# A change to a kernel

A Trainium2 kernel in raw Bass. Each change is traced through the code before it is run; then its result is given, and at the end why.

## The inputs

The reference program's inputs, by name, type and shape:

~~~text
L0_attn_x: float32 [16, 256, 128]
L0_attn_a_log: float32 [128, 16]
L0_attn_b: float32 [128, 16]
L0_attn_c: float32 [128, 16]
L0_attn_dt_w: float32 [128, 128]
L0_attn_dt_b: float32 [128]
L0_attn_conv_w: float32 [128, 1, 3]
L0_attn_conv_b: float32 [128]
L0_ffn_ln_g: float32 [128]
L0_ffn_ln_b: float32 [128]
L0_ffn_Wq: float32 [128, 1024]
L0_ffn_Wk: float32 [128, 1024]
L0_ffn_Wv: float32 [128, 1024]
L0_ffn_q_scale: float32 [16, 1, 64]
L0_ffn_k_scale: float32 [16, 1, 64]
L0_ffn_Wo: float32 [1024, 128]
L0_ffn_gate_w: float32 [128, 8]
L0_ffn_gate_b: float32 [8]
L0_ffn_w1: float32 [8, 128, 512]
L0_ffn_b1: float32 [8, 512]
L0_ffn_w2: float32 [8, 512, 128]
L0_ffn_b2: float32 [8, 128]
~~~

## The kernel

This version passes the check below. Parts that the changes do not touch are left out, as marked.

~~~python
from contextlib import ExitStack
import numpy as np
import concourse.bass as bass
from concourse import mybir
from concourse.alu_op_type import AluOpType as ALU
F32 = mybir.dt.float32
F16 = mybir.dt.float16
BF16 = mybir.dt.bfloat16
ACT = mybir.ActivationFunctionType
AX = mybir.AxisListType
NSEQ, SEQ, D = 16, 256, 128
P = 128
T = SEQ // P
H, DH = 16, 64
NP = H // 2
HD = H * DH
NE, FF = 8, 512
FC = FF // P
DS = 16
NJ = 4 * T
NL = NP
VW = DH + 2
WS = 64.0
LN_EPS, L2_EPS = 1e-5, 1e-12
QK_SCALE = 10.0
DT_MIN, DT_MAX = 0.001, 0.1
MASKED = -1e9
LAST = NSEQ - 1
KG = 14
KN = 8
KO, KOA = 19, 2
KE = 9
KC = 5
def build(nc, x, a_log, b, c, dt_w, dt_b, conv_w, conv_b, ln_g, ln_b, Wq, Wk, Wv, q_scale, k_scale,
          Wo, gate_w, gate_b, w1, b1, w2, b2, out):
    ctx = ExitStack()
    with ctx:
        def sb(name, shape, dt=F32):
            return ctx.enter_context(nc.sbuf_tensor(name, shape, dt))
        def sem(name):
            return ctx.enter_context(nc.semaphore(name))
# ... lines 42 to 105 left out
        P32 = sb("P32", [P, 3, 2, 2 * SEQ])
        rr = sb("rr", [P, 2, 2 * T])
        On = sb("On", [P, 2, T, 2 * DH])
        OT = sb("OT", [P, NP, SEQ])
# ... lines 110 to 136 left out
        est = sb("est", [P, T, 6])
        emv = sb("emv", [P, T, 2])
        eve = sb("eve", [P, T])
        er = sb("er", [P, T])
        e1 = sb("e1", [P, T, D])
        e2 = sb("e2", [P, T, D])
        xy = sb("xy", [P, T, D])
        fin = sb("fin", [P, T, D])
        xres = sb("xres", [P, T, D])
        xb = sb("xb", [P, T, D])
        W1COLS = NE // 2 * FF
        W32 = raw[:, 0:6, :].rearrange("p a n -> p (a n)")
        W132 = hid[:, :, :, :].rearrange("p r c n -> p (r c n)")
        sel32 = P32[:, :, :, :].rearrange("p r a n -> p (r a n)")[:, 0:8 * P].rearrange("p (h k) -> p h k", h=8)
        S2 = ctx.enter_context(nc.psum_tensor("S2", [P, 2, 512], F32))
        O2 = ctx.enter_context(nc.psum_tensor("O2", [P, 2, 512], F32))
        O = [O2[:, n, :] for n in range(2)]
        J = [ctx.enter_context(nc.psum_tensor(f"J{n}", [P, 512], F32)) for n in range(2)]
        U = [ctx.enter_context(nc.psum_tensor(f"U{n}", [P, 512], F32)) for n in range(2)]
        names = """d_small d_cols d_wq d_wk d_wv d_w1 d_w2 d_wo x_loaded xres_loaded fin_free
            const_pool const_vec w_high w_low w1_high w1_low setup_tr setup_vec setup_act
            n_const g_vec g_root g_tr
            qk_ready qk_raw qk_sum n_vec n_act unit t_ready t_hi t_lo v_ready v_done
            m_ready mx_done mt_ready mt_done
            st_ready ex_done sel_done pv_done rr_done on_done ot_ready ot_done
# ... lines 162 to 176 left out
        def tiles(ap):
            return ap.rearrange("(t p) d -> p t d", p=P)
        def bodies(prologue, body, tail):
            prologue()
            for i in range(NSEQ):
                body(i, older=i >= 2, old=i >= 1, new=i < LAST, newer=i < LAST - 1)
            tail()
        def from_one(eng, semaphore, value):
            if not isinstance(value, int) or value > 0:
                eng.wait_ge(semaphore, value)
        def chunk(t, kind, half):
            return 4 * half + 2 * t + kind
        def v_bank(s, j):
            return (J if s > 0 else U)[j % 2]
        def max_bank(s, p):
            return O2 if s == 0 and p % 2 == 1 else S2
        def gates_of(s):
            return gate_last if s == LAST else gate
        def sum_of(s):
            return acc_last if s == LAST else acc
        def split_h2(s):
            return (hTh, hTl) if s == LAST else (h2h, h2l)
        def z2_bank(s):
            return J[0][:, 0:SEQ] if s == LAST else U[0][:, 0:SEQ]
        def logits_bank(s):
            return J[0][:, SEQ:SEQ + T * NE] if s == LAST else U[1][:, 0:T * NE]
        def gate_bank(s):
            return J[1] if s == LAST else O[1]
        def y_bank(s):
            return S2[:, 1, 0:SEQ] if s == LAST else U[1][:, 0:SEQ]
        TURN_AT = {0: 0, 1: 2, 3: 4, 4: 6}
        MAX_AT = {1 + p: (p,) for p in range(NP)}
        block = ctx.enter_context(nc.Block())
        @block.sync
        def _(sp):
            def load_x(s):
                if not isinstance(s, int) or s > 0:
                    sp.wait_ge(g_vec, (s - 1) * KG + 10)
                sp.dma_start(xin[:, :, :], tiles(x[s])).then_inc(x_loaded, 16)
            def load_xres(s):
                if not isinstance(s, int) or s > 0:
                    sp.wait_ge(xb_done, s)
                sp.dma_start(xres[:, :, :], tiles(x[s])).then_inc(xres_loaded, 16)
            def store_out(s):
                sp.wait_ge(e_vec, (s + 1) * KE)
                sp.dma_start(tiles(out[s]), fin[:, :, :]).then_inc(fin_free, 16)
            def load_w1(half):
                if half == 1:
                    sp.wait_ge(w1_low, 1)
                e0 = half * NE // 2
                sp.dma_start(W132.rearrange("p (e f) -> p e f", e=NE // 2),
                             w1[e0:e0 + NE // 2].rearrange("e p f -> p e f")).then_inc(d_w1, 16)
            def prologue():
                load_x(0)
                sp.dma_start(W32[:, 0:HD], Wq).then_inc(d_wq, 16)
                sp.dma_start(W32[:, HD:2 * HD], Wk).then_inc(d_wk, 16)
                sp.dma_start(W32[:, 2 * HD:3 * HD], Wv).then_inc(d_wv, 16)
                sp.dma_start(qsr[:, :], q_scale.rearrange("(p a) o d -> p (a o d)", a=2)).then_inc(d_small, 16)
                sp.dma_start(ksr[:, :], k_scale.rearrange("(p a) o d -> p (a o d)", a=2)).then_inc(d_small, 16)
                load_x(1)
                for dst, src in ((al, a_log), (bs, b), (cs, c), (gws, gate_w), (b2s, b2)):
                    sp.dma_start(dst[:, :], src).then_inc(d_small, 16)
                sp.dma_start(grow[:, :], ln_g.partition_broadcast(P)).then_inc(d_small, 16)
                sp.dma_start(brow[:, :], ln_b.partition_broadcast(P)).then_inc(d_small, 16)
                sp.dma_start(gbrow[:, :], gate_b.partition_broadcast(P)).then_inc(d_small, 16)
                sp.dma_start(w2s[:, :, :].rearrange("p (e c) n -> p e c n", e=NE),
                             w2.rearrange("e (c p) n -> p e c n", p=P)).then_inc(d_w2, 16)
                sp.dma_start(wos[:, :, :], Wo.rearrange("(c p) n -> p c n", p=P)).then_inc(d_wo, 16)
                load_xres(0)
                load_w1(0)
            def body(i, older, old, new, newer):
                if newer:
                    load_x(i + 2)
                if not old:
                    load_w1(1)
                if old:
                    load_xres(i)
                if older:
                    store_out(i - 2)
            def tail():
                store_out(LAST - 1)
                store_out(LAST)
                sp.wait_ge(fin_free, 16 * (NSEQ + 1))
            bodies(prologue, body, tail)
        @block.tensor
        def _(pe):
            mm, tr = nc.tensor.matmul, nc.tensor.transpose
            def turn(s):
                pe.wait_ge(g_vec, s * KG + 10)
                if not isinstance(s, int) or s > 0:
                    pe.wait_ge(t_lo, s * NL - 1)
                for t in range(T):
                    tr(J[0][:, t * P:(t + 1) * P], xn[:, t, :], ident[:, :])
                for t in range(T):
                    last = tr(J[0][:, SEQ + t * P:SEQ + (t + 1) * P], z[:, t, :], ident[:, :])
                last.then_inc(g_tr, 1)
            def split(dst, t, w0, ready):
                hi, lo = hTh[:, t * P:(t + 1) * P], hTl[:, t * P:(t + 1) * P]
                mm(dst, hi, wh[:, w0:w0 + 512], start=True, stop=False)
                mm(dst, lo, wh[:, w0:w0 + 512], start=False, stop=False)
                mm(dst, hi, wl[:, w0:w0 + 512], start=False, stop=True).then_inc(ready, 1)
# ... lines 278 to 287 left out
            def project_v(s, j):
                if j >= 2:
                    pe.wait_ge(v_done, s * 2 * T + j - 1)
                elif s > 0:
                    pe.wait_ge(qk_raw, (s + 1) * NJ - 1 + j)
                t, w = divmod(j, 2)
                split(v_bank(s, j)[:, :], t, 2 * HD + w * 512, v_ready)
            def turn_qk(s, n):
# ... lines 296 to 298 left out
                if n < 2 and s > 0:
                    pe.wait_ge(v_done, s * 2 * T + 3 + n)
                elif n < 2:
                    pe.wait_ge(qk_raw, NJ - 1 + n)
                else:
                    pe.wait_ge(t_lo, s * NL + n - 1)
                for a in range(2):
                    c0 = ((2 * quarter + a) % 4) * P
                    for t in range(T):
                        last = tr(J[n % 2][:, (a * T + t) * P:(a * T + t + 1) * P],
                                  raw[:, chunk(t, kind, half), c0:c0 + P], ident[:, :])
                last.then_inc(t_ready, 1)
            def scores_for_max(s, p):
                pe.wait_ge(t_hi, s * NL + 2 * (p // 2) + 2)
# ... lines 313 to 325 left out
                for a in range(2):
                    for c0 in (0, 2 * P):
                        last = mm(bank[:, a, c0:c0 + P], identb[:, :], maskb[:, :], start=False, stop=True,
                                  skip_group_check=True)
                last.then_inc(m_ready, 1)
            def turn_max(s, g):
                pe.wait_ge(mx_done, s * 2 * NP + NP * (g + 1))
                if g == 0:
                    if not isinstance(s, int) or s < LAST:
                        pe.wait_ge(g_vec, (s + 1) * KG + 12)
                    else:
                        pe.wait_ge(t_lo, (s + 1) * NL - 1)
                else:
                    pe.wait_ge(tanh_done, s + 1)
                for t in range(T):
                    last = tr(J[g][:, t * P:(t + 1) * P],
                              mxn[:, t, g, :], ident[:, :])
                last.then_inc(mt_ready, 1)
            def scores(s, p):
                if p == 0:
                    pe.wait_ge(t_lo, (s + 1) * NL)
                    pe.wait_ge(mx_done, (s + 1) * 2 * NP)
                    pe.wait_ge(mt_done, 2 * s + 1)
                else:
                    pe.wait_ge(ex_done, s * NP + p)
                if p == NP // 2:
                    pe.wait_ge(mt_done, 2 * s + 2)
                g, hh = divmod(2 * p, 8)
                for kb in range(T):
                    for n in range(4):
                        for a in range(2):
                            r, q = slice(a * DH, (a + 1) * DH), slice(kb * P, SEQ)
                            keys = (sel[r, hh + a, :], KTh[r, p, kb * P:(kb + 1) * P],
                                    KTh[r, p, kb * P:(kb + 1) * P], KTl[r, p, kb * P:(kb + 1) * P])[n]
                            queries = (mT[r, g, q], QTh[r, p, q], QTl[r, p, q], QTh[r, p, q])[n]
                            last = mm(S2[:, a, kb * SEQ:kb * P + SEQ], keys, queries,
                                      start=(n == 0), stop=(n == 3), skip_group_check=True)
                last.then_inc(st_ready, 1)
            def weigh(s, p, before):
                pe.wait_ge(sel_done, s * NP + p + 1)
                if p == 0:
                    pe.wait_ge(v_done, (s + 1) * 2 * T)
                if p < 2 and before:
                    pe.wait_ge(acc_done, (s - 1) * NE * T - 2 * (1 - p))
                from_one(pe, ot_done, s * NP + p - 1)
                for t in range(T):
                    for a in range(2):
                        dst = O[p % 2][:, (2 * t + a) * VW:(2 * t + a + 1) * VW]
                        for kb in range(t + 1):
                            c0 = kb * SEQ + (t - kb) * P
                            last = mm(dst, P32[:, p % 3, a, c0:c0 + P], Vx[:, kb, 2 * p + a, :],
                                      start=(kb == 0), stop=(kb == t))
                last.then_inc(pv_done, 1)
            def turn_o(s, p):
                pe.wait_ge(on_done, s * NP + p + 1)
                for t in range(T):
                    last = tr(O[p % 2][:, t * P:(t + 1) * P], On[:, p % 2, t, :], ident[:, :])
                last.then_inc(ot_ready, 1)
            def output(s):
                pe.wait_ge(ot_done, (s + 1) * NP)
                pe.wait_ge(ex_done, (s + 1) * NP)
                for t in range(T):
                    for m in range(HD // P):
                        last = mm(S2[:, 0, t * P:(t + 1) * P], OT[:, m, t * P:(t + 1) * P],
                                  wos[:, m, :], start=(m == 0), stop=(m == HD // P - 1))
                last.then_inc(wo_ready, 1)
            def turn_y(s):
                pe.wait_ge(y_done, (s + 1) * DS)
                if s < LAST:
                    from_one(pe, gelu_done, s * NE * FC)
                for t in range(T):
                    last = tr(y_bank(s)[:, t * P:(t + 1) * P], y[:, s % 2, t * P:(t + 1) * P], ident[:, :])
                last.then_inc(y_tr, 1)
            def turn_z2(s):
                pe.wait_ge(o_vec, s * KO + 7)
                if s < LAST:
                    from_one(pe, gelu_done, s * NE * FC)
                else:
                    pe.wait_ge(mt_done, 2 * s + 1)
                for t in range(T):
                    last = tr(z2_bank(s)[:, t * P:(t + 1) * P], z2[:, t, :], ident[:, :])
                last.then_inc(o_tr, 1)
            def gate_logits(s):
                pe.wait_ge(o_vec, s * KO + 8)
                if s < LAST:
                    pe.wait_ge(xy_done, s + 1)
                for t in range(T):
                    last = mm(logits_bank(s)[:, t * NE:(t + 1) * NE], h2T[:, t * P:(t + 1) * P], gws[:, :],
                              start=True, stop=True)
                last.then_inc(o_gate, 1)
            def turn_gate(s, weighed):
                pe.wait_ge(o_vec, s * KO + 17)
                if s < LAST:
                    pe.wait_ge(ot_done, weighed)
                else:
                    pe.wait_ge(mt_done, 2 * s + 2)
                for t in range(T):
                    last = tr(gate_bank(s)[:, t * P:(t + 1) * P], gates_of(s)[:, t, :], ident[:, :])
                last.then_inc(o_gT, 1)
            def gated_b2(s):
                pe.wait_ge(o_vec, s * KO + 18)
                for t in range(T):
                    last = mm(gate_bank(s)[:, SEQ + t * P:SEQ + (t + 1) * P], gateT[0:NE, t * P:(t + 1) * P], b2s[:, :],
                              start=True, stop=True)
                last.then_inc(o_b2, 1)
            def expert_up(s, e):
                hi, lo = split_h2(s)
                for q in (2 * e, 2 * e + 1):
                    if q == 0:
                        pe.wait_ge(o_vec, s * KO + 10)
                    elif q == 1:
                        pe.wait_ge(o_vec, s * KO + 11)
                    if q >= 2 or s == LAST:
                        pe.wait_ge(gelu_done, s * NE * FC + 2 * (q - 1))
                    for m in range(2):
                        f = (2 * q + m) * P
                        dst = U[q % 2][:, m * SEQ:(m + 1) * SEQ]
                        mm(dst, w1h[:, f:f + P], hi[:, :], start=True, stop=False)
                        mm(dst, w1h[:, f:f + P], lo[:, :], start=False, stop=False)
                        last = mm(dst, w1l[:, f:f + P], hi[:, :], start=False, stop=True)
                    last.then_inc(w1_ready, 1)
            def expert_down(s, e, weighed):
                pe.wait_ge(gelu_done, s * NE * FC + FC * (e + 1))
                if s == LAST:
                    pe.wait_ge(acc_done, s * NE * T + T * (e - 1))
                elif e == 0:
                    pe.wait_ge(ot_done, weighed - 1)
                elif e == 1:
                    pe.wait_ge(o_vec, (s + 1) * KO)
                else:
                    pe.wait_ge(acc_done, s * NE * T + T * (e - 1))
                for t in range(T):
                    for m in range(FC):
                        last = mm(O[e % 2][:, t * P:(t + 1) * P], hid[:, e % 2, m, t * P:(t + 1) * P],
                                  w2s[:, e * FC + m, :], start=(m == 0), stop=(m == FC - 1))
                last.then_inc(w2_ready, 1)
            def step_sizes(s):
                pe.wait_ge(c_vec, s * KC + 3)
                pe.wait_ge(t_lo, (s + 1) * NL)
                mm(J[1][:, 0:SEQ], dtwT[:, :], xf[:, :], start=True, stop=True).then_inc(dt_ready, 1)
            def prologue():
                pe.wait_ge(const_vec, 3)
                turn(0)
                pe.wait_ge(w_low, 2)
                for j in range(NJ):
                    project(0, j)
                    if j == 3:
                        pe.wait_ge(d_cols, 16 * 7)
                        tr(U[1][:, 0:D], dtw[:, :], ident[:, :])
                        pe.wait_ge(setup_vec, 1)
                        tr(U[1][:, D:D + NE * FC], b1r[:, :], ident[0:NE * FC, 0:NE * FC])
                        tr(U[1][:, D + NE * FC:D + NE * FC + NP], wcr[:, :], ident[0:NP, 0:NP]
                           ).then_inc(setup_tr, 1)
                pe.wait_ge(w_low, 3)
                pe.wait_ge(setup_vec, 2)
                project_v(0, 0)
                project_v(0, 1)
                for n in range(NL):
                    turn_qk(0, n)
                    if n % 2 == 1:
                        scores_for_max(0, n - 1)
                        scores_for_max(0, n)
                    if n == 3:
                        project_v(0, 2)
                        project_v(0, 3)
                turn(1)
                step_sizes(0)
                turn_max(0, 0)
                pe.wait_ge(d_w2, 16)
                pe.wait_ge(d_wo, 16)
            def body(i, older, old, new, newer):
                for k in range(NP + 2):
                    if k < NP:
                        scores(i, k)
                    if k == 0:
                        turn_max(i, 1)
                    if new and k < NP:
                        project(i + 1, k)
                    if 1 <= k <= NP:
                        weigh(i, k - 1, older)
                    if new and k >= NP:
                        project_v(i + 1, 2 * (k - NP))
                        project_v(i + 1, 2 * (k - NP) + 1)
                    if old and k == 0:
                        turn_y(i - 1)
                    if old and k == 3:
                        turn_z2(i - 1)
                    if old and k == 5:
                        gate_logits(i - 1)
                    if k >= 2:
                        turn_o(i, k - 2)
                    if old and k == 9:
                        expert_up(i - 1, 0)
                for m in range(NE + 2):
                    if new and m in TURN_AT:
                        turn_qk(i + 1, TURN_AT[m])
                        turn_qk(i + 1, TURN_AT[m] + 1)
                    if m == 0:
                        output(i)
                    if old and m == 1:
                        turn_gate(i - 1, (i + 1) * NP)
                    if new:
                        for p in MAX_AT.get(m, ()):
                            scores_for_max(i + 1, p)
                    if old and 1 <= m < NE:
                        expert_up(i - 1, m)
                    if old and m == 1:
                        gated_b2(i - 1)
                    if not new and m == 4:
                        turn_z2(i)
                    if not new and m == 5:
                        gate_logits(i)
                    if not new and m == 8:
                        turn_gate(i, 0)
                        expert_up(i, 0)
                    if new and m == 8:
                        turn_max(i + 1, 0)
                    if old and 1 <= m <= NE:
                        expert_down(i - 1, m - 1, (i + 1) * NP)
                    if not new and m == 8:
                        gated_b2(i)
                    if newer and m == 6:
                        turn(i + 2)
                    if new and m == 7:
                        step_sizes(i + 1)
                    if not old and m == NE + 1:
                        pe.wait_ge(w1_low, 2)
            def tail():
                for e in range(1, NE + 1):
                    if e < NE:
                        expert_up(LAST, e)
                    expert_down(LAST, e - 1, 0)
                    if e == 2:
                        turn_y(LAST)
            bodies(prologue, body, tail)
        @block.scalar
        def _(act):
            fn = nc.scalar.activation
            def with_exp_and_ln():
                nc.scalar.preload_act_table_set("natural_log_exp_and_others")
            def with_gelu_and_tanh():
                nc.scalar.preload_act_table_set("gelu_apprx_tanh_and_others")
            def inverse_root(semaphore, at, src, ln, dst, eps):
                fn(ln, src, ACT.Ln, bias=eps).then_inc(semaphore, 1)
                act.wait_ge(semaphore, at + 1)
                fn(dst, ln, ACT.Exp, scale=-0.5).then_inc(semaphore, 1)
            def copy_raw(s, j):
                act.wait_ge(qk_ready, s * NJ + j + 1)
                fn(raw[:, j, :], J[j % 2][:, :], ACT.Copy)
                from_one(act, qk_sum, s * NJ + j - 1)
                fn(sq[:, j % 2, :], J[j % 2][:, :], ACT.Square).then_inc(qk_raw, 1)
            def norm_qk(s, half):
                h = slice(half * NJ * 4, (half + 1) * NJ * 4)
                act.wait_ge(qk_sum, s * NJ + (half + 1) * NJ // 2)
                inverse_root(n_act, s * 4 + half * 2, ssq[:, h], nln[:, h], ny[:, h], eps_l2[:, :])
            def copy_v(s, j):
                t, w = divmod(j, 2)
                act.wait_ge(v_ready, s * 2 * T + j + 1)
                if j == 0:
                    from_one(act, pv_done, s * NP)
                fn(Vx[:, t, w * 8:(w + 1) * 8, 0:DH], v_bank(s, j)[:, :].rearrange("p (h d) -> p h d", d=DH),
                   ACT.Copy, scale=1.0 / WS).then_inc(v_done, 1)
            def high(s, n):
                quarter, kind = divmod(n, 2)
# ... lines 590 to 595 left out
                else:
                    fn(KTh[:, p:p + 2, :].rearrange("p a q -> p (a q)"), J[n % 2][:, :], ACT.Copy).then_inc(t_hi, 1)
            def copy_max(s, g):
                act.wait_ge(mt_ready, 2 * s + g + 1)
                fn(mT[:, g, :], J[g][:, 0:SEQ], ACT.Copy).then_inc(mt_done, 1)
            def split_w1(half):
                act.wait_ge(d_w1, 16 * (half + 1))
                fn(w1h[:, half * W1COLS:(half + 1) * W1COLS], W132, ACT.Copy, scale=WS).then_inc(w1_high, 1)
            def copy_output(s):
                act.wait_ge(wo_ready, s + 1)
                from_one(act, o_tr, s)
                fn(z2[:, :, :].rearrange("p t d -> p (t d)"), S2[:, 0, 0:SEQ], ACT.Copy).then_inc(wo_copied, 1)
            def gate_exps(s):
                act.wait_ge(o_vec, s * KO + 14)
                for t in range(T):
                    fn(ge[:, t, :], gl[:, t, :], ACT.Exp, accum_out=gs[:, t:t + 1]).then_inc(o_act, 1)
            def exps(s, p):
                act.wait_ge(st_ready, s * NP + p + 1)
                from_one(act, pv_done, s * NP + p - 2)
                fn(P32[:, p % 3, :, 0:SEQ + P], S2[:, :, 0:SEQ + P], ACT.Exp).then_inc(ex_done, 1)
            def copy_ot(s, p):
                act.wait_ge(ot_ready, s * NP + p + 1)
                if p == 0:
                    from_one(act, wo_ready, s)
                fn(OT[:, p, :], O[p % 2][:, 0:SEQ], ACT.Copy).then_inc(ot_done, 1)
            def decay(s, d):
                if d == 0:
                    act.wait_ge(c_vec, s * KC + 5)
                fn(aexp[:, d, :], dt[:, :], ACT.Exp, scale=negA[:, d:d + 1]).then_inc(a_done, 1)
            def step_tanh(s):
                act.wait_ge(dt_ready, s + 1)
                fn(th[:, :], J[1][:, 0:SEQ], ACT.Tanh, bias=half_dtb[:, :], scale=0.5
                   ).then_inc(tanh_done, 1)
            def gelus(s, e):
                for q in (2 * e, 2 * e + 1):
                    act.wait_ge(w1_ready, s * NE * 2 + q + 1)
                    if q % 2 == 0 and e >= 2:
                        act.wait_ge(w2_ready, s * NE + e - 1)
                    for m in range(2):
                        f = 2 * q + m
                        fn(hid[:, e % 2, f % FC, :], U[q % 2][:, m * SEQ:(m + 1) * SEQ],
                           ACT.Gelu_apprx_tanh, bias=b1c[:, f:f + 1], scale=1.0 / WS).then_inc(gelu_done, 1)
            def prologue():
                for n, src in enumerate((ln_g, ln_b, dt_b, conv_b)):
                    act.dma_start(cols[:, n:n + 1], src.unsqueeze(1)).then_inc(d_cols, 16)
                act.dma_start(cols[:, 4:7], conv_w.rearrange("p a k -> p (a k)")).then_inc(d_cols, 16)
                act.dma_start(dtw[:, :], dt_w).then_inc(d_cols, 16)
                act.dma_start(b1r[:, :], b1.rearrange("e (c p) -> (e c) p", p=P)).then_inc(d_cols, 16)
                with_exp_and_ln()
                act.wait_ge(const_vec, 3)
                act.wait_ge(d_wq, 16)
                fn(wh[:, 0:HD], W32[:, 0:HD], ACT.Copy, scale=WS).then_inc(w_high, 1)
                act.wait_ge(d_wk, 16)
                fn(wh[:, HD:2 * HD], W32[:, HD:2 * HD], ACT.Copy, scale=WS).then_inc(w_high, 1)
                act.wait_ge(d_wv, 16)
                fn(wh[:, 2 * HD:3 * HD], W32[:, 2 * HD:3 * HD], ACT.Copy, scale=WS).then_inc(w_high, 1)
                for j in range(NJ):
                    if j < 6:
                        act.wait_ge(w_low, j // 2 + 1)
                    copy_raw(0, j)
                    if j == 0:
                        act.wait_ge(d_small, 16 * 10)
                        fn(spt[:, 0, :], al[:, :], ACT.Abs).then_inc(setup_act, 1)
                    if j == 1:
                        act.wait_ge(setup_act, 1)
                        fn(spt[:, 1, :], spt[:, 0, :], ACT.Exp, scale=-1.0).then_inc(setup_act, 1)
                    if j == 2:
                        act.wait_ge(setup_act, 2)
                        fn(spt[:, 2, :], spt[:, 1, :], ACT.Ln, bias=1.0).then_inc(setup_act, 1)
                    if j == 5:
                        norm_qk(0, 0)
                norm_qk(0, 1)
                act.wait_ge(setup_vec, 2)
                for n in range(NL):
                    high(0, n)
                    if n in (1, 5):
                        copy_v(0, n // 4 * 2)
                        copy_v(0, n // 4 * 2 + 1)
                act.wait_ge(setup_vec, 4)
                with_gelu_and_tanh()
                step_tanh(0)
                with_exp_and_ln()
                copy_max(0, 0)
            def body(i, older, old, new, newer):
                for k in range(NP + 2):
                    if k >= 3 and k != NP:
                        copy_ot(i, k - 3)
                    if k < NP:
                        exps(i, k)
                    if k == 0:
                        copy_max(i, 1)
                    if new and 1 <= k <= NP:
                        copy_raw(i + 1, k - 1)
                    if k == NP - 1:
                        copy_ot(i, NP - 3)
                    if k < NP:
                        decay(i, 2 * k)
                        decay(i, 2 * k + 1)
                    if new and k == 5:
                        norm_qk(i + 1, 0)
                    if new and k >= 8:
                        copy_v(i + 1, 2 * k - 16)
                        copy_v(i + 1, 2 * k - 15)
                    if old and k == 7:
                        gate_exps(i - 1)
                copy_ot(i, NP - 1)
                if new:
                    norm_qk(i + 1, 1)
                    high(i + 1, 0)
                    high(i + 1, 1)
                with_gelu_and_tanh()
                for m in range(NE + 2):
                    if not old and m in (2, 6):
                        split_w1(m // 4)
                    if old and m == 0:
                        gelus(i - 1, m)
                    if m == 0:
                        copy_output(i)
                    if not new and m == 6:
                        with_exp_and_ln()
                        gate_exps(i)
                        with_gelu_and_tanh()
                    if new and m > 0 and m in TURN_AT:
                        high(i + 1, TURN_AT[m])
                        high(i + 1, TURN_AT[m] + 1)
                    if old and 1 <= m < NE:
                        gelus(i - 1, m)
                    if new and m == 8:
                        step_tanh(i + 1)
                if new:
                    with_exp_and_ln()
                    copy_max(i + 1, 0)
            def tail():
                for e in range(NE):
                    gelus(LAST, e)
            bodies(prologue, body, tail)
        @block.gpsimd
        def _(pool):
            def root_g(s):
                pool.wait_ge(g_vec, s * KG + 6)
                nc.gpsimd.tensor_tensor(gr[:, :, :].rearrange("p a t -> p (a t)"), gve[:, :, :].rearrange(
                    "p a t -> p (a t)"), minus_half[:, :], ALU.pow).then_inc(g_root, 1)
            def root_o(s):
                pool.wait_ge(o_vec, s * KO + 5)
                nc.gpsimd.tensor_tensor(orr[:, :], ove[:, :], minus_half[:, 0:T], ALU.pow).then_inc(o_root, 1)
            def root_e(s):
                pool.wait_ge(e_vec, s * KE + 5)
                nc.gpsimd.tensor_tensor(er[:, :], eve[:, :], minus_half[:, 0:T], ALU.pow).then_inc(e_root, 1)
            def units(s, half, n):
                kind, t = divmod(n, 2)
                pool.wait_ge(n_vec, s * KN + (half + 1) * KN // 2)
                j = chunk(t, kind, half)
                group = raw[:, j, :].rearrange("p (h d) -> p h d", d=DH)
                nc.gpsimd.tensor_tensor(
                    group, group, nr[:, j * 8:(j + 1) * 8].unsqueeze(2).broadcast_to([P, 8, DH]),
                    ALU.mult).then_inc(unit, 1)
            def select(s, p):
                pool.wait_ge(ex_done, s * NP + p + 1)
                diagonal = P32[:, p % 3, :, :].rearrange("p a (n q) -> p (a n) q", q=SEQ)[:, :, 0:P]
                nc.gpsimd.affine_select(out=diagonal, in_=diagonal, compare_op=ALU.is_ge, fill=0.0, base=0,
                                        pattern=[[0, 4], [1, P]], channel_multiplier=-1
                                        ).then_inc(sel_done, 1)
            def x_bias(s):
                pool.wait_ge(xres_loaded, 16 * (s + 1))
                from_one(pool, xy_done, s)
                nc.gpsimd.tensor_tensor(xb[:, :, :], xres[:, :, :],
                                        brow[:, :].unsqueeze(1).broadcast_to([P, T, D]), ALU.add
                                        ).then_inc(xb_done, 1)
            def prologue():
                nc.gpsimd.memset(minus_half[:, :], -0.5).then_inc(n_const, 1)
                nc.gpsimd.memset(ident[:, :], 0.0).then_inc(const_pool, 1)
                nc.gpsimd.memset(mask[:, :], 0.0).then_inc(const_pool, 1)
                nc.gpsimd.memset(sel32, 0.0).then_inc(const_pool, 1)
                pool.wait_ge(const_pool, 2)
                nc.gpsimd.affine_select(out=ident[:, :], in_=ident[:, :], compare_op=ALU.not_equal, fill=1.0,
                                        base=0, pattern=[[-1, P]], channel_multiplier=1
                                        ).then_inc(const_pool, 1)
                nc.gpsimd.affine_select(out=mask[:, :], in_=mask[:, :], compare_op=ALU.is_ge, fill=MASKED,
                                        base=0, pattern=[[-1, P]], channel_multiplier=1
                                        ).then_inc(const_pool, 1)
                pool.wait_ge(const_pool, 3)
                nc.gpsimd.affine_select(out=sel32, in_=sel32, compare_op=ALU.not_equal, fill=1.0,
                                        base=0, pattern=[[-1, 8], [0, P]], channel_multiplier=1
                                        ).then_inc(const_pool, 1)
                pool.wait_ge(const_pool, 6)
                nc.gpsimd.affine_select(out=sel32, in_=sel32, compare_op=ALU.not_equal, fill=1.0,
                                        base=-DH, pattern=[[-1, 8], [0, P]], channel_multiplier=1
                                        ).then_inc(const_pool, 1)
                pool.wait_ge(n_const, 1)
                root_g(0)
                root_g(1)
            def body(i, older, old, new, newer):
                for k in range(NP + 1):
                    if old and k == 0:
                        root_o(i - 1)
                    if k < NP:
                        select(i, k)
                    if older and k == 0:
                        root_e(i - 2)
                    if old and k == 0:
                        x_bias(i - 1)
                    if newer and k == 4:
                        root_g(i + 2)
                    if new and k in (6, 7):
                        units(i + 1, 0, 2 * k - 12)
                        units(i + 1, 0, 2 * k - 11)
                if new:
                    for n in range(4):
                        units(i + 1, 1, n)
            def tail():
                x_bias(LAST)
                root_o(LAST)
                root_e(LAST - 1)
                root_e(LAST)
            bodies(prologue, body, tail)
        @block.vector
        def _(dve):
            V = nc.vector
            def stats(semaphore, src, st6):
                for t in range(T):
                    V.bn_stats(st6[:, t, :], src(t)).then_inc(semaphore, 1)
            def aggregate(semaphore, done, st6, mv):
                dve.wait_ge(semaphore, done)
                V.memset(pad[:, :], 0.0)
                for t in range(T):
                    V.bn_aggr(mv[:, t, :], st6[:, t, :]).then_inc(semaphore, 1)
            def normalise(semaphore, done, dst, src, mv, r):
                dve.wait_ge(semaphore, done)
                for t in range(T):
                    V.tensor_scalar(dst[:, t, :], src(t), mv[:, t, 0:1], r[:, t:t + 1],
                                    ALU.subtract, ALU.mult).then_inc(semaphore, 1)
            def g_step(s, n):
# ... lines 828 to 833 left out
                elif n == 2:
                    dve.wait_ge(g_vec, at + 4)
                    V.tensor_scalar(gve[:, 0, :], gmv[:, :, 1], LN_EPS, None, ALU.add).then_inc(g_vec, 1)
                    V.tensor_scalar(gve[:, 1, :], gmv[:, :, 1], 1.0 + LN_EPS, LN_EPS * LN_EPS, ALU.mult, ALU.add
                                    ).then_inc(g_vec, 1)
# ... lines 839 to 854 left out
            def qk_sums(s, j):
                dve.wait_ge(qk_raw, s * NJ + j + 1)
                V.tensor_reduce(ssq[:, j * 8:(j + 1) * 8], sq[:, j % 2, :].rearrange("p (h d) -> p h d", d=DH),
                                AX.X, ALU.add).then_inc(qk_sum, 1)
            def norm_step(s, half, n):
                at = s * KN + half * KN // 2
# ... lines 861 to 876 left out
            def units(s, half, n):
                kind, t = divmod(n, 2)
                dve.wait_ge(n_vec, s * KN + (half + 1) * KN // 2)
                j = chunk(t, kind, half)
                group = raw[:, j, :].rearrange("p (h d) -> p h d", d=DH)
                V.tensor_tensor(group, group, nr[:, j * 8:(j + 1) * 8].unsqueeze(2).broadcast_to([P, 8, DH]),
                                ALU.mult).then_inc(unit, 1)
# ... lines 884 to 896 left out
            def maxima(s, p):
                dve.wait_ge(m_ready, s * NP + p + 1)
                if p == 0:
                    from_one(dve, mt_ready, 2 * s)
                g, hh = divmod(2 * p, 8)
                for t in range(T):
                    V.tensor_reduce(mxn[:, t, g, hh:hh + DH + 2:DH + 1], max_bank(s, p)[:, :, t * P:(2 * t + 1) * P], AX.X, ALU.max,
                                    negate=True).then_inc(mx_done, 1)
            def divide(s, p):
                dve.wait_ge(pv_done, s * NP + p + 1)
                heads = O[p % 2][:, 0:2 * T * VW].rearrange("p (h d) -> p h d", d=VW)
                V.reciprocal(rr[:, p % 2, :].unsqueeze(2), heads[:, :, DH:DH + 1]).then_inc(rr_done, 1)
                dve.wait_ge(rr_done, s * NP + p + 1)
                from_one(dve, ot_ready, s * NP + p - 1)
                V.tensor_tensor(On[:, p % 2, :, :].rearrange("p t (a d) -> p (t a) d", d=DH), heads[:, :, 0:DH],
                                rr[:, p % 2, :].unsqueeze(2).broadcast_to([P, 2 * T, DH]), ALU.mult
                                ).then_inc(on_done, 1)
# ... lines 914 to 965 left out
            def add_expert(s, e):
                dve.wait_ge(w2_ready, s * NE + e + 1)
                for t in range(T):
# ... lines 969 to 972 left out
                    V.scalar_tensor_tensor(sum_of(s)[:, t, :], O[e % 2][:, t * P:(t + 1) * P],
                                           gates_of(s)[:, t, e:e + 1], sum_of(s)[:, t, :], ALU.mult, ALU.add
                                           ).then_inc(acc_done, 1)
            def convolve(s, n):
                if n == 0:
# ... lines 978 to 993 left out
            def scan(s, d):
                dve.wait_ge(a_done, s * DS + d + 1)
                if d == 0:
                    dve.wait_ge(c_vec, (s + 1) * KC)
                from_one(dve, y_done, s * DS + d - 1)
                V.tensor_tensor_scan(st[:, d % 2, :], aexp[:, d, :], u[:, :], 0.0, ALU.mult, ALU.add
                                     ).then_inc(scan_done, 1)
            def add_state(s, d):
                dve.wait_ge(scan_done, s * DS + d + 1)
                if d == 0:
                    from_one(dve, y_tr, s - 1)
                    V.tensor_scalar(y[:, s % 2, :], st[:, 0, :], bc[:, 0:1], None, ALU.mult).then_inc(y_done, 1)
                else:
                    dve.wait_ge(y_done, s * DS + d)
                    V.scalar_tensor_tensor(y[:, s % 2, :], st[:, d % 2, :], bc[:, d:d + 1], y[:, s % 2, :],
                                           ALU.mult, ALU.add).then_inc(y_done, 1)
            def e_step(s, n):
                at = s * KE
                if n == 0:
                    dve.wait_ge(acc_done, (s + 1) * NE * T)
                    stats(e_vec, lambda t: sum_of(s)[:, t, :], est)
                elif n == 1:
                    aggregate(e_vec, at + 2, est, emv)
                elif n == 2:
                    dve.wait_ge(e_vec, at + 4)
                    V.tensor_scalar(eve[:, :], emv[:, :, 1], LN_EPS, None, ALU.add).then_inc(e_vec, 1)
                elif n == 5:
                    dve.wait_ge(e_root, s + 1)
                    normalise(e_vec, at + 5, e1, lambda t: sum_of(s)[:, t, :], emv, er)
                elif n == 6:
                    dve.wait_ge(e_vec, at + 7)
                    V.tensor_tensor(e2[:, :, :], e1[:, :, :],
                                    grow[:, :].unsqueeze(1).broadcast_to([P, T, D]), ALU.mult
                                    ).then_inc(e_vec, 1)
                else:
                    dve.wait_ge(e_vec, at + 8)
                    dve.wait_ge(fin_free, 16 * (s + 1))
                    dve.wait_ge(xy_done, s + 1)
                    V.tensor_tensor(fin[:, :, :], e2[:, :, :], xy[:, :, :], ALU.add).then_inc(e_vec, 1)
            def add_y(s):
                dve.wait_ge(xb_done, s + 1)
                dve.wait_ge(y_tr, s + 1)
                from_one(dve, e_vec, s * KE)
                V.tensor_tensor(xy[:, :, :].rearrange("p t d -> p (t d)"), y_bank(s),
                                xb[:, :, :].rearrange("p t d -> p (t d)"), ALU.add).then_inc(xy_done, 1)
            def prologue():
                V.memset(pad[:, :], 0.0).then_inc(fin_free, 16)
                V.memset(eps_ln[:, :], LN_EPS)
                V.memset(eps_l2[:, :], L2_EPS * WS * WS)
                V.memset(xnT[:, :], 0.0)
# ... lines 1044 to 1066 left out
                for j in range(NJ):
# ... lines 1068 to 1070 left out
                    if j == 3:
                        dve.wait_ge(setup_tr, 1)
                        V.tensor_copy(dtwT[:, :], U[1][:, 0:D])
                        V.tensor_copy(wcol[:, :], U[1][:, D + NE * FC:D + NE * FC + NP])
                        V.tensor_copy(b1c[:, :], U[1][:, D:D + NE * FC]).then_inc(setup_vec, 1)
                        norm_step(0, 0, 0)
                    if j == 4:
# ... lines 1078 to 1107 left out
            def split_w1(half):
                dve.wait_ge(w1_high, half + 1)
                V.scalar_tensor_tensor(w1l[:, half * W1COLS:(half + 1) * W1COLS], W132, WS,
                                       w1h[:, half * W1COLS:(half + 1) * W1COLS], ALU.mult, ALU.subtract
                                       ).then_inc(w1_low, 1)
            E_AT = {0: (0, 1, 2), 2: (5, 6), 3: (7,)}
            G_AT = {0: (0, 1), 3: (2,)}
            O_AT = {1: (5,), 4: (6, 7), 5: (8,), 6: (9, 10, 11), 8: (12, 13)}
            O_LAST_AT = {2: (0, 1, 2), 3: (5,), 4: (6, 7, 8), 5: (9, 10, 11), 7: (12, 13), 8: (14,), 9: (15,)}
            SCAN_AT = {1: 0, 3: 1, 5: 2, 6: 3, 8: 4, 9: 5}
            def body(i, older, old, new, newer):
                for k in range(NP + 2):
                    if k >= 2:
                        divide(i, k - 2)
# ... lines 1122 to 1131 left out
                        norm_step(i + 1, 0, 3)
                    if new and k == 9:
                        norm_step(i + 1, 1, 0)
                    if older:
                        for n in E_AT.get(k, ()):
                            e_step(i - 2, n)
                    if old and k == 4:
                        add_y(i - 1)
                    if old:
                        for n in O_AT.get(k, ()):
                            o_step(i - 1, n)
                    if newer:
                        for n in G_AT.get(k, ()):
# ... lines 1145 to 1200 left out
            def tail():
                E_TAIL = {0: (0, 1, 2), 1: (5, 6), 2: (7,)}
                for e in range(NE):
                    for n in E_TAIL.get(e, ()):
                        e_step(LAST - 1, n)
                    add_expert(LAST, e)
                    if e == 2:
                        add_y(LAST)
                for n in (0, 1, 2, 5, 6, 7):
                    e_step(LAST, n)
            bodies(prologue, body, tail)
_INS = ['x', 'a_log', 'b', 'c', 'dt_w', 'dt_b', 'conv_w', 'conv_b']
_FFN = ['ln_g', 'ln_b', 'Wq', 'Wk', 'Wv', 'q_scale', 'k_scale', 'Wo', 'gate_w', 'gate_b', 'w1', 'b1', 'w2', 'b2']
def kernel(**inputs):
# ... lines 1215 to 1218 left out
    for name in [f"L0_attn_{n}" for n in _INS] + [f"L0_ffn_{n}" for n in _FFN]:
        a = np.ascontiguousarray(inputs[name])
        arrays[f"in_{name}"] = a
        args.append(nc.dram_tensor(f"in_{name}", a.shape, mybir.dt.from_np(a.dtype), kind="ExternalInput").ap())
    shape = inputs["L0_attn_x"].shape
    args.append(nc.dram_tensor("out_dram", shape, F32, kind="ExternalOutput").ap())
# ... lines 1225 to 1228 left out
~~~

## The check

Each version is built for the chip and then run in the instruction-level simulator with its race detector on. The run must end, and the outputs must be finite and agree with the reference within bounds. A version can fail by a data race, a semaphore race, a deadlock, NaN or inf, wrong values, a read of memory that it has not written, or a refusal by the build. The simulator fills memory that was never written with NaN and refuses most reads of bytes that still belong to an earlier tile.

## Change 1, to the kernel above

~~~diff
--- before.py
+++ after.py
@@ -152,7 +152,8 @@
         O2 = ctx.enter_context(nc.psum_tensor("O2", [P, 2, 512], F32))
         O = [O2[:, n, :] for n in range(2)]
         J = [ctx.enter_context(nc.psum_tensor(f"J{n}", [P, 512], F32)) for n in range(2)]
-        U = [ctx.enter_context(nc.psum_tensor(f"U{n}", [P, 512], F32)) for n in range(2)]
+        U2 = ctx.enter_context(nc.psum_tensor("U2", [P, 2, 512], F32))
+        U = [U2[:, n, :] for n in range(2)]
         names = """d_small d_cols d_wq d_wk d_wv d_w1 d_w2 d_wo x_loaded xres_loaded fin_free
             const_pool const_vec w_high w_low w1_high w1_low setup_tr setup_vec setup_act
             n_const g_vec g_root g_tr
@@ -196,14 +197,16 @@
             return acc_last if s == LAST else acc
         def split_h2(s):
             return (hTh, hTl) if s == LAST else (h2h, h2l)
+        def score_bank(p):
+            return U2 if p % 2 == 1 else S2
         def z2_bank(s):
-            return J[0][:, 0:SEQ] if s == LAST else U[0][:, 0:SEQ]
+            return J[0][:, 0:SEQ] if s == LAST else S2[:, 0, 0:SEQ]
         def logits_bank(s):
-            return J[0][:, SEQ:SEQ + T * NE] if s == LAST else U[1][:, 0:T * NE]
+            return J[0][:, SEQ:SEQ + T * NE] if s == LAST else S2[:, 1, 0:T * NE]
         def gate_bank(s):
             return J[1] if s == LAST else O[1]
         def y_bank(s):
-            return S2[:, 1, 0:SEQ] if s == LAST else U[1][:, 0:SEQ]
+            return S2[:, 1, 0:SEQ] if s == LAST else O[0][:, 0:SEQ]
         TURN_AT = {0: 0, 1: 2, 3: 4, 4: 6}
         MAX_AT = {1 + p: (p,) for p in range(NP)}
         block = ctx.enter_context(nc.Block())
@@ -346,8 +349,15 @@
                     pe.wait_ge(t_lo, (s + 1) * NL)
                     pe.wait_ge(mx_done, (s + 1) * 2 * NP)
                     pe.wait_ge(mt_done, 2 * s + 1)
-                else:
-                    pe.wait_ge(ex_done, s * NP + p)
+                elif p == 1:
+                    from_one(pe, gelu_done, (s - 1) * NE * FC)
+                    pe.wait_ge(v_done, 2 * T)
+                else:
+                    pe.wait_ge(ex_done, s * NP + p - 1)
+                if p == 4 and s > 0:
+                    pe.wait_ge(o_vec, (s - 1) * KO + 8)
+                if p == 6 and s > 0:
+                    pe.wait_ge(o_vec, (s - 1) * KO + 11)
                 if p == NP // 2:
                     pe.wait_ge(mt_done, 2 * s + 2)
                 g, hh = divmod(2 * p, 8)
@@ -358,13 +368,15 @@
                             keys = (sel[r, hh + a, :], KTh[r, p, kb * P:(kb + 1) * P],
                                     KTh[r, p, kb * P:(kb + 1) * P], KTl[r, p, kb * P:(kb + 1) * P])[n]
                             queries = (mT[r, g, q], QTh[r, p, q], QTl[r, p, q], QTh[r, p, q])[n]
-                            last = mm(S2[:, a, kb * SEQ:kb * P + SEQ], keys, queries,
+                            last = mm(score_bank(p)[:, a, kb * SEQ:kb * P + SEQ], keys, queries,
                                       start=(n == 0), stop=(n == 3), skip_group_check=True)
                 last.then_inc(st_ready, 1)
             def weigh(s, p, before):
                 pe.wait_ge(sel_done, s * NP + p + 1)
                 if p == 0:
                     pe.wait_ge(v_done, (s + 1) * 2 * T)
+                if p == 0:
+                    from_one(pe, xy_done, s)
                 if p < 2 and before:
                     pe.wait_ge(acc_done, (s - 1) * NE * T - 2 * (1 - p))
                 from_one(pe, ot_done, s * NP + p - 1)
@@ -392,14 +404,14 @@
             def turn_y(s):
                 pe.wait_ge(y_done, (s + 1) * DS)
                 if s < LAST:
-                    from_one(pe, gelu_done, s * NE * FC)
+                    from_one(pe, acc_done, (s * NE - 1) * T)
                 for t in range(T):
                     last = tr(y_bank(s)[:, t * P:(t + 1) * P], y[:, s % 2, t * P:(t + 1) * P], ident[:, :])
                 last.then_inc(y_tr, 1)
             def turn_z2(s):
                 pe.wait_ge(o_vec, s * KO + 7)
                 if s < LAST:
-                    from_one(pe, gelu_done, s * NE * FC)
+                    pe.wait_ge(ex_done, (s + 1) * NP + 3)
                 else:
                     pe.wait_ge(mt_done, 2 * s + 1)
                 for t in range(T):
@@ -408,7 +420,7 @@
             def gate_logits(s):
                 pe.wait_ge(o_vec, s * KO + 8)
                 if s < LAST:
-                    pe.wait_ge(xy_done, s + 1)
+                    pe.wait_ge(ex_done, (s + 1) * NP + 5)
                 for t in range(T):
                     last = mm(logits_bank(s)[:, t * NE:(t + 1) * NE], h2T[:, t * P:(t + 1) * P], gws[:, :],
                               start=True, stop=True)
@@ -431,6 +443,8 @@
             def expert_up(s, e):
                 hi, lo = split_h2(s)
                 for q in (2 * e, 2 * e + 1):
+                    if q == 0 and s < LAST:
+                        pe.wait_ge(ex_done, (s + 2) * NP)
                     if q == 0:
                         pe.wait_ge(o_vec, s * KO + 10)
                     elif q == 1:
@@ -495,8 +509,13 @@
                 pe.wait_ge(d_wo, 16)
             def body(i, older, old, new, newer):
                 for k in range(NP + 2):
-                    if k < NP:
+                    if k < NP and k % 2 == 0:
                         scores(i, k)
+                        scores(i, k + 1)
+                    if old and k == 3:
+                        turn_z2(i - 1)
+                    if old and k == 5:
+                        gate_logits(i - 1)
                     if k == 0:
                         turn_max(i, 1)
                     if new and k < NP:
@@ -508,10 +527,6 @@
                         project_v(i + 1, 2 * (k - NP) + 1)
                     if old and k == 0:
                         turn_y(i - 1)
-                    if old and k == 3:
-                        turn_z2(i - 1)
-                    if old and k == 5:
-                        gate_logits(i - 1)
                     if k >= 2:
                         turn_o(i, k - 2)
                     if old and k == 9:
@@ -612,7 +627,7 @@
             def exps(s, p):
                 act.wait_ge(st_ready, s * NP + p + 1)
                 from_one(act, pv_done, s * NP + p - 2)
-                fn(P32[:, p % 3, :, 0:SEQ + P], S2[:, :, 0:SEQ + P], ACT.Exp).then_inc(ex_done, 1)
+                fn(P32[:, p % 3, :, 0:SEQ + P], score_bank(p)[:, :, 0:SEQ + P], ACT.Exp).then_inc(ex_done, 1)
             def copy_ot(s, p):
                 act.wait_ge(ot_ready, s * NP + p + 1)
                 if p == 0:
@@ -792,8 +807,6 @@
                         select(i, k)
                     if older and k == 0:
                         root_e(i - 2)
-                    if old and k == 0:
-                        x_bias(i - 1)
                     if newer and k == 4:
                         root_g(i + 2)
                     if new and k in (6, 7):
@@ -802,6 +815,7 @@
                 if new:
                     for n in range(4):
                         units(i + 1, 1, n)
+                    x_bias(i)
             def tail():
                 x_bias(LAST)
                 root_o(LAST)
@@ -1112,7 +1126,7 @@
                                        ).then_inc(w1_low, 1)
             E_AT = {0: (0, 1, 2), 2: (5, 6), 3: (7,)}
             G_AT = {0: (0, 1), 3: (2,)}
-            O_AT = {1: (5,), 4: (6, 7), 5: (8,), 6: (9, 10, 11), 8: (12, 13)}
+            O_AT = {1: (5,), 3: (6, 7), 4: (8,), 5: (9,), 6: (10, 11), 8: (12, 13)}
             O_LAST_AT = {2: (0, 1, 2), 3: (5,), 4: (6, 7, 8), 5: (9, 10, 11), 7: (12, 13), 8: (14,), 9: (15,)}
             SCAN_AT = {1: 0, 3: 1, 5: 2, 6: 3, 8: 4, 9: 5}
             def body(i, older, old, new, newer):
@@ -1135,7 +1149,7 @@
                     if older:
                         for n in E_AT.get(k, ()):
                             e_step(i - 2, n)
-                    if old and k == 4:
+                    if old and k == 0:
                         add_y(i - 1)
                     if old:
                         for n in O_AT.get(k, ()):
~~~

### Trace

1. Hunks in order.
- PSUM: `U` becomes two slices of one tensor `U2 [P, 2, 512]`, still two banks.
- Bank helpers: `score_bank(p)` gives U2 for odd p and S2 for even p. For s < LAST, z2 moves to S2 bank 0, logits to S2 bank 1, y to O[0].
- `scores`: waits for p == 1, p >= 2, p == 4 and p == 6; output through `score_bank`.
- `weigh`: p == 0 adds a wait on `xy_done`.
- `turn_y`, `turn_z2`, `gate_logits`: `gelu_done`/`xy_done` waits replaced by `acc_done` and `ex_done` waits.
- `expert_up`: q == 0 adds `ex_done`.
- PE body: scores issued in pairs at even k; `turn_z2` and `gate_logits` moved earlier within their k.
- `exps`: reads `score_bank(p)`.
- Pool body: `x_bias(i - 1)` at k == 0 removed; `x_bias(i)` at the end when `new`.
- DVE: `O_AT` rearranged; `add_y(i - 1)` moves from k == 4 to k == 0.

2. PSUM total. S2, O2, J0, J1, U2 are 2+2+1+1+2 = 8 banks of 2 KiB, which is all eight, as before. `U[n]` is now a `[P, 512]` slice; `U[1][:, 0:D]` and `U[q % 2][:, m * SEQ:...]` stay in a single bank. `exps` reads `[:, :, 0:384]` of U2 with the same shape it used on S2, and ScalarE may read PSUM. This is legal.

3. Is U2 free at scores(s, 1)? For s=0, `v_done >= 4` covers the four V copies out of U, and the setup transposes in U[1] were copied before `project_v(0, 0)`, which waits `setup_vec >= 2`. For s=1, the last user is exps(0, 7); PE's `output(0)` waited `ex_done >= 8`. For s=2, `gelu_done >= 32` means all gelus of sequence 0, the last expert users. The general wait `(s - 1) * NE * FC` covers sequences 0..s-2, exactly those whose `expert_up` ran in the bodies up to s-1. Covered.

4. Reuse inside a sequence: scores(s, p) for p >= 2 waits `ex_done >= s*8 + p - 1`, so exps p-2, the same bank's last reader, is done. For p=2 this is count 1, for p=7 count 6. Good.

5. Does pairing block the PE? At k=2 scores 3 needs exps 1, which needs `pv_done >= 8i - 1`: met. At k=4 scores 5 needs exps 3, which needs `pv_done >= 8i + 1`, from weigh 0 at k=1. ACT runs `copy_ot(i, 0)` before exps 3; `turn_o(i, 0)` was issued at k=2. At k=6 scores 7 needs exps 5, hence weigh 2 (k=3) and `turn_o(i, 2)` (k=4). No cycle in these.

6. S2 sharing. `turn_z2(i-1)` at k=3 waits `ex_done >= 8i + 3`, so exps 2 has left S2; it is issued after scores 3 (U2). Scores 4 then waits `o_vec >= (i-1)*19 + 8`. `gate_logits` waits `ex_done >= 8i + 5`, so exps 4 is done, and scores 6 waits `o_vec ... + 11`. Which `o_step` reads each bank is in left-out lines, so whether +8 and +11 cover every read cannot be settled here.

7. O[0] for y. In body 1, `turn_y(0)` has `from_one(..., -2)`, skipped; `output(0)` already waited `ot_done >= 8`, so copy_ot(0, 6) has left O[0]. In body 2, `acc_done >= (8 - 1)*2 = 14` covers expert 6 of sequence 0, the last even expert. Then weigh(i, 0) waits `xy_done >= i`, meaning add_y(i-1) has read O[0]. PE issues `turn_y` at k=0 and weigh 0 at k=1, the right order.

8. `x_bias` order. Pool body 0 runs x_bias(0), with `xres_loaded >= 16`. Pool body 1 runs x_bias(1), with `xy_done >= 1`. The range is 0..14 in bodies plus LAST in the tail: each once. SP's `load_xres(i)` waits `xb_done >= i`, given at the end of Pool body i-1. These close, provided `add_y` proceeds.

9. Does `add_y` proceed at its new place? Its waits are `xb_done >= s + 1`, `y_tr >= s + 1`, and `from_one(dve, e_vec, s * KE)`. Body 1, s=0: the value 0 is skipped; xb_done 1 comes from Pool body 0, y_tr 1 from PE body 1 k=0. It passes, xy_done = 1, and weigh(1, 0) goes on.

10. Body 2, s=1: the last wait is `e_vec >= 9`. Increments per sequence: `stats` 2, `aggregate` 2, `eve` 1, `normalise` 2, `e2` 1, `fin` 1, total 9 = KE. So 9 requires `e_step(0, 7)`, the `fin` addition. Where is it issued? In body i with `older`, `e_step(i - 2, n)` follows `E_AT = {0: (0, 1, 2), 2: (5, 6), 3: (7,)}`, which the change leaves alone. At body 2 k=0 the DVE issues e_steps 0, 1, 2 of sequence 0, bringing `e_vec` to 5. Steps 5 and 6 are at k=2 and step 7 at k=3.

11. The next printed line in that trip is now `if old and k == 0: add_y(i - 1)`, so the DVE stops at `e_vec >= 9` with the count at 5. The remaining four increments come from instructions later in the same DVE stream. Could another engine raise `e_vec`? Pool's `root_e(0)` waits `e_vec >= 5` but increments `e_root`; SP and Pool only wait on it. In the old version add_y sat at k=4, after `e_step(0, 7)` at k=3, so the wait was met.

12. Could the left-out body lines supply the missing steps earlier? The ones before the `E_AT` block are unseen, but step 7 there would double the count of a sequence whose `E_AT` steps are printed; the totals in step 10 allow each once. The wait is also a real guard: `xy` has one buffer and `fin` of sequence 0 reads `xy` before add_y(1) overwrites it.

13. Consequences: `xy_done` stays 1, so PE stops at weigh(2, 0) on `xy_done >= 2`; `exps(2, 3)` on ACT waits `pv_done >= 17` and stops; Pool and SP follow. Nothing can break the ring.

14. Weighing. The self-wait of the DVE at body 2, k=0 is certain on every schedule. A race through the unseen `o_step` reads in body 1 is only a possibility; the printed waits of bodies 0 and 1 closed. The forecast is a hang: `add_y(1)` waits for `e_vec` 9 in front of the instructions that would produce it.

Verdict before the run: it deadlocks (chance of passing: 3 in 100).

### Result

The version deadlocked.

~~~text
DeadlockException: Deadlock detected!
simulate(): machine quiescent with 23 timeline(s) still parked — deadlock:
  core 0 I-11155: parked on SemWait { wait: SyncWait { sync_type: semaphore, id: 139, ant_name: Some("st_ready"), wait_mode: sem_ge_imm, wait_value: Some(19), wait_reg: None }, receive_overhead_ns: 4 }
  core 0 I-13962: parked on SemWait { wait: SyncWait { sync_type: semaphore, id: 140, ant_name: Some("ex_done"), wait_mode: sem_ge_imm, wait_value: Some(19), wait_reg: None }, receive_overhead_ns: 35 }
  core 0 I-1520: parked on SemWait { wait: SyncWait { sync_type: semaphore, id: 170, ant_name: Some("xy_done"), wait_mode: sem_ge_imm, wait_value: Some(2), wait_reg: None }, receive_overhead_ns: 12 }
[cut]
~~~

## Trying a fix

Step 11 found it: `add_y(1)` waits for `e_vec` 9 ahead of `e_step(0, 7)`. `xy_done` 2 is `weigh(2, 0)`; `st_ready` 19 is `exps(2, 2)`; `ex_done` 19 is Pool's `select(2, 2)`, so `root_e(0)` ran. Moving `add_y` behind `divide(2, 0)` would close another ring.

~~~diff
--- before.py
+++ after.py
@@ -1125,5 +1125,5 @@
                                        w1h[:, half * W1COLS:(half + 1) * W1COLS], ALU.mult, ALU.subtract
                                        ).then_inc(w1_low, 1)
-            E_AT = {0: (0, 1, 2), 2: (5, 6), 3: (7,)}
+            E_AT = {0: (0, 1, 2, 5, 6, 7)}
             G_AT = {0: (0, 1), 3: (2,)}
             O_AT = {1: (5,), 3: (6, 7), 4: (8,), 5: (9,), 6: (10, 11), 8: (12, 13)}
~~~

All nine `e_vec` increments now precede `add_y` at k == 0. `e_step` 5 needs `root_e`, which Pool passed while the DVE was parked there; step 7 needs `xy_done` i - 1 and an older store, both from earlier bodies. The guards keep their counts. The new risk is a fault hidden until now: left-out `o_step` reads of S2, or the `o_vec` + 11 wait of scores 6 against DVE work at k == 6. Chance of passing: 60 in 100.

The patched version passed the check.

The pass confirms that `e_step(i - 2, 5)` to `(i - 2, 7)` can run at k=0; the patched version was not run on a chip. The patch cures the fault and leaves every wait as it was. It gives up the gap between steps 2 and 5, in which the DVE did other work while Pool ran `root_e`. Steps 5 to 7 and `add_y` at k=1, still before `divide`, would likely also do; left-out lines stand there.

## Why change 1 failed

The rule comes from the code: an in-order stream cannot wait for increments that it issues later itself. In the passing kernel `add_y` stood at k=4, behind the `fin` addition at k=3, so the wait was already met when the stream reached it. The Trainium skill's hang-debugging page lists unsatisfiable semaphore waits as a hang cause, so a chip would hang too (not run).

The trace in hindsight. The forecast was right, by the real cause; steps 10 and 11 decided it. Step 13 is false in one link: "`exps(2, 3)` on ACT waits `pv_done >= 17` and stops". ACT stops one earlier, in `exps(2, 2)`, because `scores(2, 2)` is issued at k=2, after the blocked `weigh(2, 0)` at k=1. Steps 6 and 12 touched left-out lines. The doubt in step 6, whether `o_vec` +8 and +11 cover the reads of S2, is settled for the checker by the pass, since the patched version leaves those waits alone; it is not settled for the chip.

To carry over. When a consumer is moved earlier in an engine's stream, recount every semaphore it waits on at the new place, and check that no needed increment is issued later in that same stream, or in another stream behind a wait that only the consumer can release. If the wait guards a single buffer's reuse, keep it. Then either leave the consumer behind the instructions that meet the wait, or move those instructions ahead of it too, after checking that their own waits can be met there.
